# A change to a kernel

A Trainium2 kernel in Tile. Each change is traced through the code before it is run; then its result is given, and at the end why.

## The inputs

From the reference program:

~~~python
kernel_name = 'mk_xattn_ffn_d1_seqx_r4_f78b94'
~~~

The reference program's inputs, by name, type and shape:

~~~text
x: float32 [4, 512, 256]
ctx_1024: float32 [4, 1024, 256]
mask_BxS2_ik0: int32 [4, 1024]
L0_xattn_w_q: float32 [256, 256]
L0_xattn_w_k: float32 [256, 256]
L0_xattn_w_v: float32 [256, 256]
L0_xattn_w_o: float32 [256, 256]
L0_ffn_ln1_weight: float32 [256]
L0_ffn_ln1_bias: float32 [256]
L0_ffn_ln2_weight: float32 [256]
L0_ffn_ln2_bias: float32 [256]
L0_ffn_qkv_weight: float32 [384, 256]
L0_ffn_proj_weight: float32 [256, 256]
L0_ffn_router_weight: float32 [8, 256]
L0_ffn_moe_w1: float32 [8, 256, 512]
L0_ffn_moe_w2: float32 [8, 512, 256]
~~~

## The kernel

This version passes the check below. Parts that the changes do not touch are left out, as marked.

~~~python
from contextlib import ExitStack
import concourse.bass as bass
import concourse.tile as tile
from concourse import mybir
from concourse._compat import with_exitstack
F32 = mybir.dt.float32
I32 = mybir.dt.int32
AF = mybir.ActivationFunctionType
ALU = mybir.AluOpType
AX = mybir.AxisListType
PSUM = bass.MemoryType.PSUM
ENGINE = mybir.EngineType
P = 128
B, S, SK, D = 4, 512, 1024, 256
H, DK, KVH, REP = 16, 16, 4, 4
E, F = 8, 512
NQT = S // P
NKC = SK // P
NC = H // 4
KC = D // P
M = B * NC
EPS = 1e-5
SCALE = 0.25
MASKED = -40000.0
AHEAD = 10
FEW = 0.5
PAIRED = 8 * M - AHEAD
VRING = 12
KRING = 3
ROW = D + E + 1
TOKENS = B * S
FAR = 1.0e6
FIRST, SECOND, TILES, EARLY_ALL = 9, 17, 39, 14
SHARED = 2 * E * KC * F + FIRST * ROW + 2 * D + 2 * S + 3 * D
W1RING = 8
LISTS = (FIRST, SECOND - FIRST, TILES - SECOND)
ORDERED = {ENGINE.PE, ENGINE.Activation, ENGINE.DVE, ENGINE.Pool, ENGINE.SP}
C_ROPE = 0
C_FOLD = C_ROPE + SK
C_ID = C_FOLD + P
C_DEN = C_ID + P
C_SPREAD = C_DEN + NC * H
C_KROWS = C_SPREAD + NC * P
C_QROW = C_KROWS + P
C_MAXROW = C_QROW + P
C_RANK = C_MAXROW + P
C_END = C_RANK + E
class Plan:
    VECTOR = 2.0
    def __init__(self):
        self.pieces = []
    def add(
        self, cost, first, last, f, *args, behind=None, lag=1, also=None, vector=0, slack=0
    ):
        waits = [(n, l) for n, l in ((behind, lag), (also, 1)) if n is not None]
        self.pieces.append([cost, first, last, f, args, waits, None, vector, slack])
        return len(self.pieces) - 1
    def chain(self, first, last, pieces, behind=None, other=()):
        slack = last - first - sum(p[1] for p in pieces)
        at = first
# ... lines 61 to 76 left out
    def spread(self, start, end):
        steps = {T: [] for T in range(start, end)}
        left = sorted(range(len(self.pieces)), key=lambda n: (self.pieces[n][2], n))
        for T in range(start, end):
# ... lines 81 to 85 left out
            for n in list(left):
                cost, first, last, f, args, waits, _, vector, _ = self.pieces[n]
                done = [(self.pieces[k][6], lag) for k, lag in waits]
                if first > T or not all(d is not None and d + lag <= T for d, lag in done):
                    continue
                if last > T and cost and taken and taken + cost / 2 > rate:
                    continue
                if last > T and vector and taken_vector + vector > self.VECTOR:
                    continue
                self.pieces[n][6] = T
# ... lines 96 to 104 left out
    def length(T, cost, vector):
        if T < 0:
            return 0.1 * (cost + vector)
        own, vectors = (3.3, 2.5) if T < PAIRED else (2.2, 0.0)
        tensor = max(own + cost, 4.0 + 0.2 * cost if T < PAIRED else 0.0)
        late = max(vectors + vector - tensor, 0.0)
        return tensor + 0.7 * late + 0.1 * cost**2 + 0.05 * vector**2
    def level(self, start, end):
        cost, vector = dict.fromkeys(range(start, end), 0.0), dict.fromkeys(range(start, end), 0.0)
# ... lines 114 to 119 left out
        def change(T, sign, piece):
            c, v = sign * piece[0], sign * piece[7]
            return self.length(T, cost[T] + c, vector[T] + v) - self.length(T, cost[T], vector[T])
        moved = True
        while moved:
            moved = False
            for n, piece in enumerate(self.pieces):
# ... lines 127 to 130 left out
                for T in range(low, high + 1):
                    if T != at and change(T, 1, piece) < gain - 0.01:
                        gain, piece[6] = change(T, 1, piece), T
                if piece[6] != at:
# ... lines 135 to 161 left out
):
    nc = tc.nc
    keep = ctx.enter_context(tc.tile_pool(name="keep", bufs=1))
    k2 = ctx.enter_context(tc.tile_pool(name="k2", bufs=2))
    k3 = ctx.enter_context(tc.tile_pool(name="k3", bufs=3))
    psw = ctx.enter_context(tc.tile_pool(name="psw", bufs=4, space=PSUM))
    pss = ctx.enter_context(tc.tile_pool(name="pss", bufs=3, space=PSUM))
    pso = ctx.enter_context(tc.tile_pool(name="pso", bufs=1, space=PSUM))
    ahead = [False]
    def bank(name, maxima=False):
        if ahead[0] and not maxima:
            return pss.tile([P, 512], F32, tag="s", name=name)
        return psw.tile([P, 512], F32, tag="w", name=name)
    ident = keep.tile([P, P], F32, name="ident")
    rank = keep.tile([P, E], F32, name="rank")
    xt = keep.tile([P, B, NQT, D], F32, name="xt")
    wo_sb = keep.tile([P, KC, D], F32, name="wo_sb")
    qkv_sb = keep.tile([P, KC, 384], F32, name="qkv_sb")
    proj_sb = keep.tile([P, KC, D], F32, name="proj_sb")
    router_sb = keep.tile([P, KC, E], F32, name="router_sb")
    ln_sb = keep.tile([P, 4, KC], F32, name="ln_sb")
    power = keep.tile([P, 1], F32, name="power")
    shared = keep.tile([P, SHARED], F32, name="shared")
    given = [0]
    def part(n, size):
        at = [given[0] + size * i for i in range(n)]
        given[0] += n * size
        return [shared[:, a : a + size] for a in at]
    WEIGHTS = E * KC * F
    SLOT = H * 2 * DK
# ... lines 192 to 211 left out
    def turn(ring):
        n = turns[id(ring)] = turns.get(id(ring), -1) + 1
        return ring[n % len(ring)]
    nc.gpsimd.memset(power, -0.5)
    def power_of(v, n, tag, name):
        r = k2.tile([P, n], F32, tag=f"r{tag}", name=f"r{name}")
        nc.gpsimd.tensor_tensor(r, v, power.to_broadcast([P, n]), ALU.pow)
        return r
    def newton(v, r, n, tag, name):
        s = k2.tile([P, n], F32, tag=f"s{tag}", name=f"s{name}")
        nc.vector.scalar_tensor_tensor(s, v, -0.5, r, ALU.mult, ALU.mult)
        nc.vector.tensor_tensor(s, s, r, ALU.mult)
        nc.vector.scalar_tensor_tensor(r, s, 1.5, r, ALU.add, ALU.mult)
    def statistics(src, n, tag, name):
        st = k2.tile([P, n, 6], F32, tag=f"st{tag}", name=f"st{name}")
        mv = k2.tile([P, n, 2], F32, tag=f"mv{tag}", name=f"mv{name}")
        for i in range(n):
            nc.vector.bn_stats(st[:, i, :], src(i))
            nc.vector.bn_aggr(mv[:, i, :], st[:, i, :])
        return mv
# ... lines 232 to 250 left out
    def wide(name, tag="wide", bufs=2):
        return k2.tile([P, KC, 2 * P], F32, tag=tag, name=name, bufs=bufs)
    def numbers(name, pattern, base, per_partition=0):
        n = 1
        for _, count in pattern:
            n *= count
        i = k2.tile([P, 64], I32, tag="numbers", name=f"{name}_i", bufs=1)
        nc.gpsimd.iota(i[:, 0:n], pattern=pattern, base=base, channel_multiplier=per_partition)
        f = keep.tile([P, n], F32, name=name)
        nc.gpsimd.tensor_copy(f, i[:, 0:n])
        return f
    table = tc.dram_tile([E * TOKENS, ROW], F32, name="table")
    given_rows = [tc.dram_tile([2 * TOKENS, D], F32, name=f"given_rows{n}") for n in range(2)]
    filled, scattered, returned = [], [], ([], [])
    gate = keep.tile([P, B, NQT, 2], F32, name="gate")
    named = {}
    def prepare():
        named["token"] = numbers("token", [[P, B * NQT]], TOKENS, 1)
        zeros = named["zeros"] = keep.tile([P, ROW], F32, name="zeros")
        nc.gpsimd.memset(zeros, 0.0)
        nc.gpsimd.memset(zeros[:, ROW - 1 : ROW], FAR)
        ones = named["ones"] = keep.tile([P, P], F32, name="ones")
        nc.gpsimd.memset(ones, 1.0)
        before = named["before"] = keep.tile([P, P], F32, name="before")
        nc.gpsimd.affine_select(
            before, ones, pattern=[[1, P]], compare_op=ALU.is_gt, fill=0.0, base=0, channel_multiplier=-1
        )
        base0 = named["base0"] = numbers("base0", [[TOKENS, E]], 0)
        named["count"] = numbers("count", [[1, max(LISTS)]], 0)
        named["full"] = numbers("full", [[P, TOKENS // P]], P)
        base = named["base"] = keep.tile([P, E], F32, name="base")
        nc.gpsimd.tensor_copy(base, base0)
        earlier = named["earlier"] = keep.tile([P, E, E], F32, name="earlier")
# ... lines 284 to 289 left out
    def fill(e):
        filled.append(
            nc.sync.dma_start(
                out=table[e * TOKENS : (e + 1) * TOKENS, :].rearrange("(k p) w -> p k w", p=P),
                in_=named["zeros"].unsqueeze(1).to_broadcast([P, TOKENS // P, ROW]),
            )
        )
    def after(inst, others):
        for o in others:
            tc.add_manual_dep(
                inst.ins,
                o.ins.name,
                mybir.DependencyInfo(mybir.DependencyClass.Sync, mybir.DependencyReason.DATA),
                reason="rows of a table",
            )
    keys, values = {}, {}
    HALF = 2 * H
    def norms_of(b, h):
        n = f"n{b}_{h}"
        mv = statistics(lambda i: xt[:, b, 2 * h + i, :], 2, "n", n)
        v = k2.tile([P, 2, 2], F32, tag="vn", name=f"v{n}")
        nc.vector.tensor_scalar(v[:, 0, :], mv[:, :, 1], EPS, None, ALU.add)
        nc.vector.reciprocal(v[:, 1, :], v[:, 0, :])
        nc.vector.tensor_tensor(v[:, 1, :], v[:, 1, :], mv[:, :, 1], ALU.mult)
        nc.vector.tensor_scalar(v[:, 1, :], v[:, 1, :], EPS, None, ALU.add)
        flat = v.rearrange("p a t -> p (a t)")
        return mv, flat, power_of(flat, 4, "n", n)
    def norms_end(b, h, mv, flat, r):
        n = f"{b}_{h}"
        newton(flat, r, 4, "n", f"n{n}")
        both = k2.tile([P, 2], F32, tag="both", name=f"both{n}")
        back = k2.tile([P, 2], F32, tag="back", name=f"back{n}")
        minus = k2.tile([P, 2], F32, tag="minus2", name=f"minus2{n}")
        nc.vector.tensor_tensor(both, r[:, 0:2], r[:, 2:4], ALU.mult)
        nc.vector.tensor_tensor(back, flat[:, 2:4], r[:, 2:4], ALU.mult)
        nc.vector.scalar_tensor_tensor(minus, mv[:, :, 0], -1.0, both, ALU.mult, ALU.mult)
        return both, back, minus
    late = {}
    def products_of(name, b):
        if b < B - 1:
            return k2.tile([P, B - 1, HALF, DK], F32, tag="pr", name=name, bufs=1)
        return late["pool"].tile([P, B, HALF, DK], F32, tag="prlast", name=name, bufs=2)
    def of_half(shape, tag, n, last):
        if last:
            return late["pool"].tile(shape, F32, tag=f"{tag}last", name=f"{tag}{n}", bufs=2)
        return k2.tile(shape, F32, tag=tag, name=f"{tag}{n}", bufs=1)
    def half(b, h):
        n = f"{b}_{h}"
        last = b == B - 1
        mv, *rest = norms_of(b, h)
        yield "D2 G1.2"
        both, back, minus = norms_end(b, h, mv, *rest)
        t0 = 2 * h
        if last:
            yield "D1.1!"
        hn = k2.tile([P, 2, D], F32, tag="hn", name=f"hn{n}")
# ... lines 346 to 358 left out
        transposed(hT, lambda i: hn[:, i, :], f"psh{n}", 0)
        yield "P0.5 A1.1!"
        if h == 0:
            keys[b] = keep.tile([P, NQT, KVH * DK], F32, tag=f"keys{b}", name=f"keys{b}")
            values[b] = keep.tile([P, NQT, KVH * DK], F32, tag=f"values{b}", name=f"values{b}")
        q = of_half([P, 2, D], "q", n, last)
        for i in range(2):
            ps = bank(f"psq{n}_{i}")
            for c in range(KC):
                nc.tensor.matmul(
                    ps[:, :384],
                    hT[:, c, i * P : (i + 1) * P],
                    qkv_sb[:, c, :],
                    start=(c == 0),
                    stop=(c == KC - 1),
                )
            nc.scalar.copy(q[:, i, :], ps[:, :D])
            copy = nc.scalar.copy if last else nc.vector.tensor_copy
            copy(keys[b][:, t0 + i, :], ps[:, D : D + KVH * DK])
            copy(values[b][:, t0 + i, :], ps[:, D + KVH * DK : 384])
            yield "P1.3 A0.9!"
        def of_batch(kv, j):
            return (
                kv[j][:, t0 : t0 + 2, :]
                .rearrange("p t (k d) -> p (t k) d", d=DK)
                .unsqueeze(2)
                .to_broadcast([P, 2 * KVH, REP, DK])
            )
        def grouped(x):
            return x.rearrange("p (k r) d -> p k r d", r=REP)
        if b == 0:
            yield
            yield
            yield
            at = k2.tile([P, HALF, DK], F32, tag="at", name=f"at{n}", bufs=1)
            nc.gpsimd.tensor_copy(grouped(at), of_batch(values, 0))
            yield
        else:
            engine = nc.vector if last else nc.gpsimd
            pr = products_of(f"pr{n}", b)
            for j in range(b + 1):
                engine.tensor_tensor(
                    grouped(pr[:, j]),
                    grouped(q.rearrange("p i (h d) -> p (i h) d", d=DK)),
                    of_batch(keys, j),
                    ALU.mult,
                )
            yield "D2.8"
            sc = k2.tile([P, B, HALF], F32, tag="sc", name=f"sc{n}")[:, 0 : b + 1, :]
            top = k2.tile([P, HALF], F32, tag="top", name=f"top{n}")
            by_head = sc.rearrange("p j n -> p n j")
            over = [P, b + 1, HALF]
            nc.vector.tensor_reduce(sc, pr[:, 0 : b + 1], AX.X, ALU.add)
            nc.vector.tensor_reduce(top, by_head, AX.X, ALU.max)
            nc.vector.tensor_tensor(sc, sc, top.unsqueeze(1).to_broadcast(over), ALU.subtract)
            if last:
                yield "D3!"
            nc.scalar.activation(sc, sc, AF.Exp, scale=SCALE)
            yield "E0.3"
            nc.vector.tensor_reduce(top, by_head, AX.X, ALU.add)
            nc.vector.reciprocal(top, top)
            nc.vector.tensor_tensor(sc, sc, top.unsqueeze(1).to_broadcast(over), ALU.mult)
            yield "D1"
            engine = nc.vector if last or (b, h) == (2, 1) else nc.gpsimd
            at = k2.tile([P, HALF, DK], F32, tag="at", name=f"at{n}", bufs=1)
            pr = products_of(f"pv{n}", b)
            for j in range(b + 1):
                engine.tensor_tensor(
                    grouped(pr[:, j] if j else at),
                    of_batch(values, j),
                    sc[:, j, :]
                    .rearrange("p (k r) -> p k r", r=REP)
                    .unsqueeze(3)
                    .to_broadcast([P, 2 * KVH, REP, DK]),
                    ALU.mult,
                )
            if last:
                yield "D2.8"
            for j in range(1, b + 1):
                engine.tensor_tensor(at, at, pr[:, j], ALU.add)
            yield "D2.1!"
        aT = wide(f"aT{n}")
        rows_of = at.rearrange("p (i h) d -> p i (h d)", i=2)
        transposed(aT, lambda i: rows_of[:, i, :], f"psa{n}")
        yield "P0.5 A0.6!"
        h2 = k2.tile([P, 2, D], F32, tag="h2", name=f"h2{n}", bufs=1)
        for i in range(2):
            ps = bank(f"psp{n}_{i}")
            for c in range(KC):
                nc.tensor.matmul(
                    ps[:, 0:D],
                    aT[:, c, i * P : (i + 1) * P],
                    proj_sb[:, c, :],
                    start=(c == 0),
                    stop=(c == KC - 1),
                )
            nc.vector.scalar_tensor_tensor(
                h2[:, i, :], hn[:, i, :], back[:, i : i + 1], ps[:, 0:D], ALU.mult, ALU.add
            )
            yield "P0.9 D0.5"
        mv2 = statistics(lambda i: h2[:, i, :], 2, "m", f"m{n}")
        v = k2.tile([P, 2], F32, tag="vm", name=f"vm{n}")
        nc.vector.tensor_scalar(v, mv2[:, :, 1], EPS, None, ALU.add)
        r = power_of(v, 2, "m", f"m{n}")
        nc.gpsimd.tensor_tensor(xt[:, b, t0 : t0 + 2, :], xt[:, b, t0 : t0 + 2, :], h2, ALU.add)
        yield "D1.4 G0.8"
        newton(v, r, 2, "m", f"m{n}")
        rows = k2.tile([P, 2, ROW], F32, tag="rows", name=f"rows{n}")
        if last:
            away = k2.tile([P, 2], F32, tag="away", name=f"away{n}")
            nc.vector.scalar_tensor_tensor(away, mv2[:, :, 0], -1.0, r, ALU.mult, ALU.mult)
            yield "D0.8!"
        for i in range(2):
            of = slice(i, i + 1)
            if last:
                nc.scalar.activation(
                    rows[:, i, 0:D], h2[:, i, :], AF.Identity, bias=away[:, of], scale=r[:, of]
                )
            else:
                nc.vector.tensor_scalar(
                    rows[:, i, 0:D], h2[:, i, :], mv2[:, i, 0:1], r[:, of], ALU.subtract, ALU.mult
                )
        yield "A1.2!"
        xT = wide(f"xT{n}")
        transposed(xT, lambda i: rows[:, i, :], f"psx{n}", 2)
        yield "P0.5 A1.1!"
        ps = bank(f"psl{n}")
        for i in range(2):
            for c in range(KC):
                nc.tensor.matmul(
                    ps[:, i * E : (i + 1) * E],
                    xT[:, c, i * P : (i + 1) * P],
                    router_sb[:, c, :],
                    start=(c == 0),
                    stop=(c == KC - 1),
                )
        small = [P, 2, E]
        lg = k2.tile(small, F32, tag="lg", name=f"lg{n}")
        m = k2.tile([P, 2, 1], F32, tag="m", name=f"m{n}")
        lgs = ps[:, 0 : 2 * E].rearrange("p (i e) -> p i e", e=E)
        nc.vector.tensor_reduce(m, lgs, AX.X, ALU.max)
        nc.vector.tensor_tensor(lg, lgs, m.to_broadcast(small), ALU.subtract)
        if last:
            yield "P1 D0.4!"
        nc.scalar.activation(lg, lg, AF.Exp)
        yield "E0.3"
        nc.vector.tensor_reduce(m, lg, AX.X, ALU.add)
        nc.vector.reciprocal(m, m)
        nc.vector.tensor_tensor(lg, lg, m.to_broadcast(small), ALU.mult)
        cand = k2.tile(small, F32, tag="cand", name=f"cand{n}")
        left = k2.tile(small, F32, tag="left", name=f"left{n}")
        ranks = rank.unsqueeze(1).to_broadcast(small)
        picks = k2.tile([P, 2, 2, E], F32, tag="picks", name=f"picks{n}")
        def largest(dst, src, k):
            g = gate[:, b, t0 : t0 + 2, k : k + 1]
            nc.vector.tensor_reduce(gate[:, b, t0 : t0 + 2, k], src, AX.X, ALU.max)
            nc.vector.tensor_tensor(cand, src, g.to_broadcast(small), ALU.is_equal)
            nc.vector.tensor_tensor(cand, cand, ranks, ALU.mult)
            nc.vector.tensor_reduce(m, cand, AX.X, ALU.max)
            nc.vector.tensor_tensor(dst, cand, m.to_broadcast(small), ALU.is_equal)
        largest(picks[:, 0], lg, 0)
        yield "D1.7"
        nc.vector.scalar_tensor_tensor(left, picks[:, 0], -2.0, lg, ALU.mult, ALU.add)
        largest(picks[:, 1], left, 1)
        chosen = k2.tile(small, F32, tag="chosen", name=f"chosen{n}")
        nc.vector.tensor_tensor(chosen, picks[:, 0], picks[:, 1], ALU.add)
        nc.gpsimd.tensor_copy(rows[:, :, D : D + E], picks[:, 0])
        token = named["token"]
        nc.gpsimd.tensor_copy(rows[:, :, D + E], token[:, NQT * b + t0 : NQT * b + t0 + 2])
        yield "D1.5 G0.4!"
        base, before, ones = named["base"], named["before"], named["ones"]
        ps = bank(f"psr{n}")
        nc.tensor.matmul(ps[:, 0:E], before, chosen[:, 0, :], start=True, stop=True)
        nc.tensor.matmul(ps[:, E : 2 * E], before, chosen[:, 1, :], start=True, stop=False)
        nc.tensor.matmul(ps[:, E : 2 * E], ones, chosen[:, 0, :], start=False, stop=True)
        for i in range(2):
            nc.tensor.matmul(
                ps[:, 2 * E : 3 * E], ones, chosen[:, i, :], start=(i == 0), stop=(i == 1)
            )
        place = k2.tile(small, F32, tag="place", name=f"place{n}")
        nc.vector.tensor_tensor(
            place,
            ps[:, 0 : 2 * E].rearrange("p (i e) -> p i e", e=E),
            base.unsqueeze(1).to_broadcast(small),
            ALU.add,
        )
        nc.vector.tensor_tensor(base, ps[:, 2 * E : 3 * E], base, ALU.add)
        nc.vector.tensor_tensor(
            picks, picks, place.unsqueeze(1).to_broadcast([P, 2, 2, E]), ALU.mult
        )
        pos = k2.tile([P, 2, 2], F32, tag="pos", name=f"pos{n}")
        nc.vector.tensor_reduce(pos, picks, AX.X, ALU.add)
        index = k2.tile([P, 2, 2], I32, tag="index", name=f"index{n}")
        nc.vector.tensor_copy(index, pos)
        yield "P1.1 D1"
        for i in range(2):
            for k in range(2):
                scatter(index[:, k, i : i + 1], rows[:, i, :], scattered, "rows")
                if len(scattered) == 1:
                    after(scattered[0], filled)
            yield "G2.6"
    def scatter(index, rows, group, name):
        inst = nc.gpsimd.indirect_dma_start(
            out=table,
            out_offset=bass.IndirectOffsetOnAxis(ap=index, axis=0),
            in_=rows,
            in_offset=None,
            bounds_check=E * TOKENS - 1,
            oob_is_err=False,
        )
        tc.declare_no_dep(inst.ins, group=name, reason="each writes rows of its own")
        tc.add_to_no_dep_group(name, inst.ins)
        group.append(inst)
    PARTS = [
        (0, 1, 1.7), (0, 2, 1.9), (0.45, 1, 0), (1.3, 1, 0.4), (1.3, 1, 0.4), (0, 1, 0), (0, 2, 1.8),
        (0, 1, 0.8), (0, 1, 0), (0.45, 2, 0), (0.86, 1, 0.5), (0.86, 1, 0.5), (0, 1, 1.4),
        (0, 2, 1.3), (0.45, 1, 0), (0.9, 1, 0.4), (0, 1, 1.7), (0, 1, 1.6), (1.1, 1, 1), (0, 1, 0),
        (0, 1, 0),
    ]
    done = keep.tile([P, E], F32, name="done")
    nc.vector.memset(done, 0.0)
    planned = {}
    def in_tiles(dst, n, name):
        ge = k2.tile([P, E, TOKENS // P], F32, tag="sc", name=f"ge{name}")
        over = [P, E, TOKENS // P]
        nc.vector.tensor_tensor(
            ge,
            n.unsqueeze(2).to_broadcast(over),
            named["full"].unsqueeze(1).to_broadcast(over),
            ALU.is_ge,
        )
        nc.vector.tensor_reduce(dst, ge, AX.X, ALU.add)
    def rows_so_far(pool, more, name):
        n = pool.tile([P, E], F32, tag=f"ln{name}", name=f"ln{name}")
        nc.vector.scalar_tensor_tensor(
            n, named["base"], more, named["base0"], ALU.add, ALU.subtract
        )
        return n
    def plan_list(pool, T, name, last):
        base0, count, G = named["base0"], named["count"], 2 * E if last else E
        n = pool.tile([P, G], F32, tag=f"lh{name}", name=f"lh{name}")
        if last:
            start = late["start"]
            in_tiles(n[:, E:], rows_so_far(pool, P - 1.0, name), name)
            nc.vector.tensor_tensor(n[:, E:], n[:, E:], start[:, E:], ALU.subtract)
            nc.vector.tensor_tensor(n[:, 0:E], start[:, E:], start[:, 0:E], ALU.subtract)
            earlier = late["earlier"]
        else:
            start, earlier = done, named["earlier"]
            in_tiles(n, rows_so_far(pool, 0.0, name), name)
            nc.vector.tensor_tensor(n, n, done, ALU.subtract)
        pairs = pool.tile([P, G, G], F32, tag=f"pairs{G}", name=f"pairs{name}")
        nc.vector.tensor_tensor(pairs, earlier, n.unsqueeze(1).to_broadcast([P, G, G]), ALU.mult)
        excl = pool.tile([P, G], F32, tag=f"excl{G}", name=f"excl{name}")
        incl = pool.tile([P, G], F32, tag=f"incl{G}", name=f"incl{name}")
        nc.vector.tensor_reduce(excl, pairs, AX.X, ALU.add)
        nc.vector.tensor_tensor(incl, excl, n, ALU.add)
        yield "D2.2"
        end = pool.tile([P, 1], F32, tag=f"lend{name}", name=f"lend{name}")
        nc.vector.tensor_scalar(end, incl[:, G - 1 : G], -1.0, None, ALU.add)
        which = pool.tile([P, T], F32, tag=f"which{T}", name=f"which{name}")
        nc.vector.tensor_scalar(which, count[:, 0:T], end, None, ALU.min)
        past = pool.tile([P, T, G + 1], F32, tag=f"past{T}", name=f"past{name}")
        over = [P, T, G]
        nc.vector.memset(past[:, :, 0:1], 1.0)
        nc.vector.tensor_tensor(
            past[:, :, 1:],
            incl.unsqueeze(1).to_broadcast(over),
            which.unsqueeze(2).to_broadcast(over),
            ALU.is_le,
        )
        hot = pool.tile([P, T, G], F32, tag=f"hot{T}", name=f"hot{name}")
        nc.vector.tensor_tensor(hot, past[:, :, 0:G], past[:, :, 1:], ALU.subtract)
        v = pool.tile([P, G // E, E], F32, tag=f"lv{name}", name=f"lv{name}")
        flat = v.rearrange("p s e -> p (s e)")
        nc.vector.tensor_tensor(flat, start, excl, ALU.subtract)
        nc.vector.scalar_tensor_tensor(
            v,
            v,
            float(P),
            base0.unsqueeze(1).to_broadcast([P, G // E, E]),
            ALU.mult,
            ALU.add,
        )
        if not last:
            step = pool.tile([P, E], F32, tag=f"lstep{name}", name=f"lstep{name}")
            nc.vector.tensor_scalar(step, excl, -1.0, float(T), ALU.mult, ALU.add)
            nc.vector.tensor_scalar(step, step, 0.0, None, ALU.max)
            nc.vector.tensor_tensor(step, step, n, ALU.min)
            nc.vector.tensor_tensor(done, done, step, ALU.add)
        yield "D2.4"
        sums = pool.tile([P, 3, T], F32, tag=f"sums{T}", name=f"sums{name}")
        temp = pool.tile([P, T, G], F32, tag=f"temp{T}", name=f"temp{name}")
        nc.vector.tensor_tensor(temp, hot, flat.unsqueeze(1).to_broadcast(over), ALU.mult)
        nc.vector.tensor_reduce(sums[:, 0, :], temp, AX.X, ALU.add)
        nc.vector.scalar_tensor_tensor(
            sums[:, 0, :], which, float(P), sums[:, 0, :], ALU.mult, ALU.add
        )
        nc.vector.tensor_reduce(sums[:, 1, :], past[:, :, 1:], AX.X, ALU.add)
        if last:
            nc.vector.scalar_tensor_tensor(
                sums[:, 1, :], past[:, :, E], -float(E), sums[:, 1, :], ALU.mult, ALU.add
            )
        nc.vector.tensor_scalar(sums[:, 2, :], sums[:, 1, :], float(KC), None, ALU.mult)
        nc.vector.tensor_scalar(sums[:, 1, :], sums[:, 1, :], float(KC * F), None, ALU.mult)
        at = pool.tile([P, 3, T], I32, tag=f"list{T}", name=f"list{name}")
        nc.vector.tensor_copy(at, sums)
        beyond = None
        if last:
            beyond = pool.tile([P, T], F32, tag="beyond", name=f"beyond{name}")
            nc.vector.tensor_scalar(
                beyond, count[:, 0:T], end, FAR, ALU.is_gt, ALU.mult
            )
            nc.vector.tensor_tensor(hot[:, :, 0:E], hot[:, :, 0:E], hot[:, :, E:], ALU.add)
        planned[name] = hot[:, :, 0:E], at, beyond
        yield "D2"
    tiles, lists, number = [], {}, {}
    def memory_of(name, what, shape, kind):
        return (keep if name == "a" else late["pool"]).tile(
            shape, kind, tag=f"{what}{name}", name=f"{what}{name}"
        )
    def load_list(name, T, memory):
        hot, at, beyond = planned["c" if name == "d" else name]
        at0 = FIRST if name == "d" else 0
        of = slice(at0, at0 + T)
        rows = memory.rearrange("p (t w) -> p t w", w=ROW)
        first, end = {"a": (0, 16), "b": (16, 24), "c": (24, 32), "d": (0, 0)}[name]
        for i in range(T):
            n = at0 + i
            tiles.append((name, i, rows[:, i, :], at[0:1, 1, n : n + 1], at[0:1, 2, n : n + 1]))
            others_ = scattered[first:end] if i == 0 else ()
            unloaded.append((name, i, rows[:, i, :], at[0:1, 0, n : n + 1], others_))
        number[name] = memory_of(name, "number", [P, T, 1], I32)
        load_tiles()
        lists[name] = rows, hot[:, of, :], None if beyond is None else beyond[:, of]
    def gates(name, i0, i1):
        rows, hot, beyond = lists[name]
        while any(u[0] == name and u[1] < i1 for u in unloaded):
            load_row()
        of = slice(i0, i1)
        T = i1 - i0
        g8 = k2.tile([P, LISTS[2] - FIRST, E], F32, tag="g8", name=f"g8{name}{i0}", bufs=1)[:, 0:T, :]
        to = k2.tile([P, LISTS[2] - FIRST], F32, tag="to", name=f"to{name}{i0}", bufs=1)[:, 0:T]
        nc.vector.tensor_tensor(g8, rows[:, of, D : D + E], hot[:, of, :], ALU.mult)
        nc.vector.tensor_reduce(to, g8, AX.X, ALU.add)
        nc.vector.scalar_tensor_tensor(
            to, to, -float(TOKENS), rows[:, of, D + E], ALU.mult, ALU.add
        )
        if beyond is not None:
            nc.vector.tensor_tensor(to, to, beyond[:, of], ALU.add)
        nc.vector.tensor_copy(number[name][:, of, 0], to)
    w1_of, unloaded = [], []
    used = [0]
    def load_row():
        name, _, rows, at, others_ = unloaded.pop(0)
        row = nc.sync.value_load(at, min_val=0, max_val=E * TOKENS - P)
        inst = nc.sync.dma_start(out=rows, in_=table[bass.ds(row, P), :])
        after(inst, others_)
    def load_tiles():
        while len(w1_of) < len(tiles) and len(w1_of) < used[0] + W1RING - (used[0] > 0):
            name, i = tiles[len(w1_of)][0:2]
            for _ in range(1 if name != "d" and i < 4 else 2):
                if unloaded:
                    load_row()
            expert = nc.sync.value_load(tiles[len(w1_of)][4], min_val=0, max_val=(E - 1) * KC)
            w1_of.append(turn(w1_ring).rearrange("p (c f) -> p c f", f=F))
            nc.sync.dma_start(
                out=w1_of[-1],
                in_=moe_w1.rearrange("e (c p) f -> p (e c) f", p=P)[:, bass.ds(expert, KC), :],
            )
    def load_w2(e):
        n = KC * F
        nc.sync.dma_start(
            out=w2_sb[:, e * n : (e + 1) * n].rearrange("p (c f) -> p c f", f=D),
            in_=moe_w2[e].rearrange("(c p) f -> p c f", p=P),
        )
    tc_order = tc.manual_schedule(engines=ORDERED)
    ctx.enter_context(tc_order)
    on, onT, oraw = {}, {}, {}
    def squares(dst, src):
        nc.vector.transpose(dst, src)
    def divide(m):
        b, g = divmod(m, NC)
        c, i = divmod(g, 2)
        if g == 0:
            onT[b] = keep.tile([P, KC, S], F32, tag="onT", name=f"onT{b}")
        if i == 0:
            on[b, c] = keep.tile([P, S], F32, tag="on", name=f"on{b}_{c}")
        o = oraw[m].rearrange("p (q d) -> p q d", d=2 * DK)
        rec = k2.tile([P, S // 32], F32, tag="rec", name=f"rec{m}")
        nc.vector.reciprocal(rec, o[:, :, DK])
        nc.vector.tensor_tensor(
            on[b, c].rearrange("p (q i d) -> p q i d", i=2, d=DK)[:, :, i, :],
            o[:, :, 0:DK],
            rec.unsqueeze(2).to_broadcast([P, S // 32, DK]),
            ALU.mult,
        )
        if i:
            squares(onT[b][:, c, :], on[b, c])
    def project_o(b, t):
        ps = bank(f"psp{b}_{t}")
        for c in range(KC):
            nc.tensor.matmul(
                ps[:, 0:D],
                onT[b][:, c, t * P : (t + 1) * P],
                wo_sb[:, c, :],
                start=(c == 0),
                stop=(c == KC - 1),
            )
        nc.vector.tensor_tensor(xt[:, b, t, :], ps[:, 0:D], xt[:, b, t, :], ALU.add)
    halves = {(b, h): half(b, h) for b in range(B) for h in range(2)}
    with ExitStack() as actx:
        a1 = actx.enter_context(tc.tile_pool(name="a1", bufs=1))
        a2 = actx.enter_context(tc.tile_pool(name="a2", bufs=2))
        wk_sb, wq_sb, wv_sb = (w.rearrange("p (c m) -> p c m", c=KC) for w in w_ring)
        mask_sb = xn_all[0 : B * NKC, 0:P].bitcast(I32)
        kT = [
            kT_even.rearrange("p (g m) -> p g m", g=NC),
            a1.tile([P, NC, SK], F32, name="kT_odd"),
        ]
        rope = kT[1][0 : 2 * DK, 0, :]
        wkp = kT[1][:, 1, :].rearrange("p (c g m) -> p c g m", c=KC, g=NC)
        wqp = kT[1][:, 2, :].rearrange("p (c g m) -> p c g m", c=KC, g=NC)
        ctx_sb = {}
        def load_ctx(b, h):
            ctx_sb[b, h] = turn(ctx_ring).rearrange("p (c s) -> p c s", c=KC)
            nc.sync.dma_start(
                out=ctx_sb[b, h],
                in_=ctxT[b].rearrange("(c p) s -> p c s", p=P)[:, :, h * 512 : (h + 1) * 512],
            )
# ... lines 789 to 809 left out
        def heads(x):
            return x.rearrange("p (h d) -> p h d", d=2 * DK)
        vaug_first = a1.tile([P, NKC, SLOT], F32, name="vaug")
# ... lines 813 to 825 left out
        kept = a1.tile([P, B * NKC], F32, name="kept")
        nc.vector.tensor_copy(kept, ps[:, 0 : B * NKC])
        lost = a1.tile([P, B * NKC], F32, name="lost")
# ... lines 829 to 841 left out
            def over(x):
                return x.unsqueeze(1).to_broadcast([P, H, x.shape[-1]])
# ... lines 844 to 853 left out
        def mask_batch(b):
            kfac[b] = turn(kfac_ring).rearrange("p (k d) -> p k d", d=2 * DK)
            nc.gpsimd.tensor_tensor(
                kfac[b],
                fac,
                kept[:, b * NKC : (b + 1) * NKC].unsqueeze(2).to_broadcast([P, NKC, 2 * DK]),
                ALU.mult,
            )
        def context(b, kc, c):
            h, i = divmod(kc, 4)
            return ctx_sb[b, h][:, c, i * P : (i + 1) * P]
        def unpaired(w, c):
            return w[:, c].rearrange("p g (j s d) -> p (g j) s d", s=2, d=DK)[:, :, 0, :]
        def project_k(b, kc):
# ... lines 868 to 881 left out
            spot = spots[kc] if b == 0 else kaug[n % KRING]
            engine = nc.vector if b == 0 and kc in (1, 3) else nc.gpsimd
            rotate(engine, spot[:, :, 0:DK], ks, kfac[b][:, kc, :])
            engine.tensor_copy(
                spot[:, :, DK + 1], lost[:, n : n + 1].to_broadcast([P, H])
            )
        def transpose_k(b, kc):
            ps = bank(f"pskt{b}_{kc}")
            spot = spots[kc] if b == 0 else kaug[(b * NKC + kc) % KRING]
            for g in range(NC):
                nc.tensor.transpose(
                    ps[:, g * P : (g + 1) * P],
                    spot[:, 4 * g : 4 * g + 4, :].rearrange("p j d -> p (j d)"),
                    ident,
                )
            nc.scalar.copy(
                kT[b % 2][:, :, kc * P : (kc + 1) * P], ps.rearrange("p (g m) -> p g m", m=P)
            )
# ... lines 900 to 913 left out
        def statistics_x(b, h):
            n = f"x{b}_{h}"
            mv = statistics(lambda i: xt[:, b, 2 * h + i, :], 2, "x", n)
            v = k2.tile([P, 2], F32, tag="vx", name=f"v{n}")
            minus = k2.tile([P, 2], F32, tag="minus", name=f"minus{n}")
            nc.vector.tensor_scalar(v, mv[:, :, 1], EPS, None, ALU.add)
            nc.vector.tensor_scalar(minus, mv[:, :, 0], -1.0, None, ALU.mult)
            xstat[b, h] = minus, v, power_of(v, 2, "x", n)
# ... lines 922 to 935 left out
        def transpose_x(b, h):
            xnT[b, h] = xnT_all.rearrange("p (c m) -> p c m", c=KC)
            transposed(xnT[b, h], lambda i: xn[b, h][:, i, :], f"psx{b}_{h}")
        def project_q(b, t):
# ... lines 940 to 952 left out
            nc.scalar.copy(qs, ps[:, 0:D].rearrange("p (h d) -> p h d", d=DK))
            engine = nc.vector if b == 0 and t in (1, 2) else nc.gpsimd
            rotate(engine, qaug[b % 2][:, t, :, 0:DK], qs, fac[:, t, :])
        q1, q2, mx, av, ex = {}, {}, {}, {}, {}
        def transpose_q(m, with_maximum):
            b, g = divmod(m, NC)
            name = f"qt{1 + with_maximum}_{m}"
            q = a2.tile([P, S], F32, tag="q2", name=name) if with_maximum else turn(q1_ring)
# ... lines 961 to 972 left out
        def maximum(m, c, j):
            b, g = divmod(m, NC)
            t, h = divmod(c, 2) if m else (c % NQT, c // NQT)
            if m not in mx:
                mx[m] = a2.tile([P, NQT, 4, 2], F32, tag="mx", name=f"mx{m}")
# ... lines 978 to 987 left out
        def maxima_done(m):
            b, g = divmod(m, NC)
            nc.vector.tensor_reduce(
                qaug[b % 2][:, :, 4 * g : 4 * g + 4, DK], mx[m], AX.X, ALU.max, negate=True
            )
        def numerators(m, kc, j, own=True):
# ... lines 994 to 996 left out
            ps = pss.tile([P, 512], F32, tag="s", name=name) if own else bank(name)
# ... lines 998 to 1004 left out
            ex[m, kc, j] = a2.tile([P, S], F32, tag="ex", name=f"ex{m}_{kc}_{j}", bufs=8)
            nc.scalar.activation(ex[m, kc, j], ps, AF.Exp, scale=SCALE)
        def products(m, kc, first, end):
            b, g = divmod(m, NC)
            if kc == 0 and first == 0:
                av[m] = pso.tile([P, S], F32, tag="av", name=f"av{m}")
            for j in range(4):
                x = ex.pop((m, kc, j)) if end == S else ex[m, kc, j]
                over = slice(first, end)
                nc.tensor.matmul(
# ... lines 1015 to 1017 left out
                    start=(kc == 0),
                    stop=(kc == NKC - 1 and end == S),
                )
            if kc == NKC - 1 and end == S:
                oraw[m] = k2.tile([P, S], F32, tag="oraw", name=f"oraw{m}", bufs=1)
                squares(oraw[m], av[m])
        def compact(dst, src):
            for c in range(KC):
                nc.gpsimd.tensor_copy(
                    dst[:, c].rearrange("p (h d) -> p h d", d=DK), unpaired(src, c)
                )
        plan = Plan()
        START, END = -AHEAD, 8 * M + 1
# ... lines 1031 to 1043 left out
        for b in range(B):
# ... lines 1045 to 1096 left out
            for kc in range(NKC):
# ... lines 1098 to 1101 left out
                k = projected[kc] if b else None
                if kc == 3 and b + 1 < B:
                    plan.add(0, start, 32 * b + 2, load_ctx, b + 1, 1, behind=p, lag=0, also=k)
                if kc == 7 and b + 2 < B:
                    plan.add(0, start, 32 * b + 6, load_ctx, b + 2, 0, behind=p, lag=0, also=k)
            if b == B - 1:
# ... lines 1108 to 1175 left out
        def others_memory():
            compact(wk_sb, wkp)
            compact(wq_sb, wqp)
            for v in vaug[NKC:]:
                nc.gpsimd.memset(v[:, :, DK:], 1.0)
            nc.gpsimd.memset(qaug[1][:, :, :, DK:], 0.0)
            nc.gpsimd.memset(qaug[1][:, :, :, DK + 1 : DK + 2], 1.0)
# ... lines 1183 to 1192 left out
        for T in range(START, END):
# ... lines 1194 to 1202 left out
            for half_ in range(2 if m < M else 0):
                for i in range(2):
                    if T >= 0:
                        maximum(m, c, 2 * i + half_)
                    if T < 0 and half_ == 0:
                        maximum(m, c, 2 * i)
                        maximum(m, c, 2 * i + 1)
                    if n >= 0:
                        numerators(n, kc, 2 * i + 1 - half_)
                if T >= 1:
                    if plan.cost[T] < FEW and T % 8 != 1:
                        products(*divmod(T - 1, 8), half_ * S // 2, (half_ + 1) * S // 2)
                    elif half_ == 0:
                        products(*divmod(T - 1, 8), 0, S)
            if m < M and c == 7:
                maxima_done(m)
            for f, args in steps.get(T, ()):
                f(*args)
    epool = ctx.enter_context(tc.tile_pool(name="experts", bufs=1))
    late["pool"] = epool
    earlier = late["earlier"] = epool.tile([P, 2 * E, 2 * E], F32, name="earlier2")
    nc.gpsimd.memset(earlier, 1.0)
# ... lines 1225 to 1233 left out
    start = late["start"] = epool.tile([P, 2 * E], F32, name="start")
# ... lines 1235 to 1249 left out
    def expert_up(k, part):
        if part == 0:
            ps_of[k] = pss.tile([P, F], F32, tag="s", name=f"psu{k}")
# ... lines 1253 to 1267 left out
    def expert_down(k, c):
        if c == 0:
            weights_of[k] = nc.tensor.value_load(tiles[k][3], min_val=0, max_val=(E - 1) * KC * F)
            ps_of[k] = pso.tile([P, 512], F32, tag="av", name=f"psy{k}")[:, 0:D]
# ... lines 1272 to 1284 left out
        for n in range(0 if k < early else 1, 1 if k < SECOND else 2):
            inst = nc.gpsimd.indirect_dma_start(
# ... lines 1287 to 1289 left out
                in_offset=None,
                bounds_check=2 * TOKENS - 1,
                oob_is_err=False,
            )
# ... lines 1294 to 1297 left out
    def final(b):
        y = epool.tile([P, 2, NQT, D], F32, tag="prlast", name=f"y{b}", bufs=2)
        table_of, last = given_rows[b == B - 1], b == B - 1
        many = 1 if last else 2
        for t in range(0, NQT, many):
            for k in range(2):
                row = k * TOKENS + b * S + t * P
                inst = (nc.scalar if last and k else nc.sync).dma_start(
                    out=y[:, k, t : t + many, :],
                    in_=table_of[row : row + many * P, :].rearrange("(t p) d -> p t d", p=P),
                )
                if t == 0 and b in (0, B - 1) and (last or k == 0):
                    after(inst, returned[b == B - 1])
        yield "G4"
        for t in range(NQT):
# ... lines 1313 to 1316 left out
            if (t + 1) % many == 0:
                of = slice(t + 1 - many, t + 1)
                (nc.scalar if last and t % 2 else nc.sync).dma_start(
                    out=out[b].rearrange("(t p) d -> p t d", p=P)[:, of, :], in_=y[:, 1, of, :]
                )
                yield "D1.6"
    early = SECOND + EARLY_ALL
    ENDS = {"a": (FIRST,), "b": (LISTS[1],), "c": (2, 5, FIRST), "d": (4, 8, LISTS[2] - FIRST)}
    def second():
        yield from halves[2, 0]
        yield from halves[2, 1]
        yield from plan_list(epool, LISTS[1], "b", False)
        load_list("b", LISTS[1], epool.tile([P, LISTS[1] * ROW], F32, name="rows_b"))
        in_tiles(start[:, E:], rows_so_far(epool, P - 1.0, "till"), "till")
        nc.vector.tensor_copy(start[:, 0:E], done)
    def third():
        divide(M - 1)
        yield "D2.1!"
        for h in range(2):
            for t in (2 * h, 2 * h + 1):
                project_o(B - 1, t)
            yield "P1.7 D0.5!"
            begin(halves[B - 1, h], "c")
    def last_list():
        yield from plan_list(epool, LISTS[2], "c", True)
        load_list("c", FIRST, rows_a)
        rest = LISTS[2] - FIRST
        load_list("d", rest, epool.tile([P, rest * ROW], F32, name="rows_d"))
    def finals():
        for b in range(B - 1):
            yield from final(b)
    clock = dict.fromkeys("PADG", 0.0)
    HOP, EARLY, LOAD = 0.15, 2.5, 1.3
    going = {}
    def passed(work):
        at = clock["P"]
# ... lines 1353 to 1364 left out
    def begin(work, name=None):
        going[work] = clock["P"], name
    def others():
        for work in sorted(going, key=lambda w: going[w][1] == "b"):
            while work in going and going[work][0] <= clock["P"]:
                name = going[work][1]
                done = next(work, None)
                if done is None:
                    del going[work]
                    if name == "c" and not any(n == "c" for _, n in going.values()):
                        begin(last_list())
                else:
                    going[work] = passed(done), name
    PIECES = (
# ... lines 1379 to 1381 left out
        (2, expert_down, (0,), "P0.9"),
        (2, expert_down, (1,), "P0.9 A0.5 G1.3"),
    )
    begin(third())
# ... lines 1386 to 1388 left out
    while going or n < len(tiles) + 2:
        if n < len(tiles) or not going:
            for behind, piece, args, work in PIECES:
# ... lines 1392 to 1397 left out
                starts = (0,) + ENDS[name]
                if piece is expert_x and i in starts:
                    gates(name, i, starts[starts.index(i) + 1])
                if piece is expert_down and args == (1,) and k == early - 1:
                    begin(finals())
                others()
# ... lines 1404 to 1432 left out
def _paired(w):
    import numpy as np
    v = w.reshape(NC, 4, DK // 2, 2, D)
    return np.ascontiguousarray(
        np.stack([v, v[:, :, :, ::-1]], 2).reshape(NC, P, D).transpose(2, 0, 1)
    )
# ... lines 1439 to 1462 left out
def kernel(**inputs):
# ... lines 1464 to 1468 left out
    for name, a in _laid_out(inputs).items():
        a = np.ascontiguousarray(a)
        arrays[f"in_{name}_dram"] = a
        args.append(
            nc.dram_tensor(
# ... lines 1474 to 1476 left out
    args.append(nc.dram_tensor("out_0_dram", (B, S, D), F32, kind="ExternalOutput").ap())
# ... lines 1478 to 1482 left out
~~~

## The check

Each version is built for the chip and then run in the instruction-level simulator with its race detector on. The run must end, and the outputs must be finite and agree with the reference within bounds. A version can fail by a data race, a semaphore race, a deadlock, NaN or inf, wrong values, a read of memory that it has not written, or a refusal by the build. The simulator fills memory that was never written with NaN and refuses most reads of bytes that still belong to an earlier tile. Tile gives a tile its slot at its first write; tiles of one tag take their slots in the order in which the code first writes them, while other ready work may be reordered; a deadlock over slots is found when the kernel is built.

## Change 1, to the kernel above

~~~diff
--- before.py
+++ after.py
@@ -556,7 +556,9 @@
                 scatter(index[:, k, i : i + 1], rows[:, i, :], scattered, "rows")
                 if len(scattered) == 1:
                     after(scattered[0], filled)
-            yield "G2.6"
+                if k == 0 and (b, h) >= (2, 1):
+                    yield "G1.3!"
+            yield "G1.3!" if (b, h) >= (2, 1) else "G2.6"
     def scatter(index, rows, group, name):
         inst = nc.gpsimd.indirect_dma_start(
             out=table,
@@ -579,7 +581,8 @@
     nc.vector.memset(done, 0.0)
     planned = {}
     def in_tiles(dst, n, name):
-        ge = k2.tile([P, E, TOKENS // P], F32, tag="sc", name=f"ge{name}")
+        pool = k2 if name == "a" else late["pool"]
+        ge = pool.tile([P, E, TOKENS // P], F32, tag="sc" if name == "a" else "ge", name=f"ge{name}")
         over = [P, E, TOKENS // P]
         nc.vector.tensor_tensor(
             ge,
~~~

### Trace

1. Hunk 1 alters the tail of `half`. For (b, h) of (2,1), (3,0) and (3,1), each scatter is followed by its own `yield "G1.3!"`, in place of one `yield "G2.6"` per pair. It touches the `scattered` order and the lives of `rows` and `index` (tags of `k2`, two slots each).
   Hunk 2 alters `in_tiles`. For any name but "a", `ge` comes from `late["pool"]` under tag "ge" instead of from `k2` under tag "sc".

2. Hunk 1, loop by hand. For (2,1): i=0, k=0 scatters, then yields; k=1 scatters, and the outer yield follows; i=1 repeats this. That is four scatters and four yields, where two yields stood before. For (0,0) to (2,0) the test is false, and the conditional expression gives "G2.6" twice, as before. The scatter arguments are unchanged: `index[:, k, i : i + 1]` and `rows[:, i, :]`.

3. Does an extra yield upset a driver that counts parts? `PARTS` has 21 entries, which suits the earlier yield count. Halves of b = 0 and 1 keep that count. Halves (2,0) and (2,1) are exhausted by `yield from halves[2, 0]` and `yield from halves[2, 1]`, and (3,h) by `next(work, None)` until it returns None. None of these counts parts. How far the plan advances (2,0) or (2,1) lies in omitted lines; any remainder is drained by `second`.

4. Is the new string legal for `passed`? Its body is left out. The forms "D3!" and "D1.5 G0.4!" already go through it, and the clock has key G, so "G1.3!" has the same grammar.

5. Are the dependencies of the lists intact? List "a" takes `scattered[0:16]`, four halves of four. List "b" takes 16 to 24, list "c" 24 to 32. `load_list("b", ...)` comes in `second` after both generators are drained, so the eight scatters of batch 2 exist by then. `last_list` begins only when no "c" work remains, so both halves of batch 3 are drained. Swaps between (3,0) and (3,1) stay within 24 to 32.

6. Could a scatter of (3,0) slip in among those of (2,1), or its `base` update precede `rows_so_far` of "b"? That would make 16 to 24 the wrong instructions, and could put batch-3 rows in a "b" tile. (3,0) starts only after `divide(M - 1)` and two `project_o` calls, then needs norms, transposes, qkv, scores, values, the projection and the router: about twenty yields. The tail of (2,1) gains two yields at the same total of G time. How far (2,1) has come by then depends on the omitted plan lines and `passed`. The printed lines show no overtaking, and this remains the main open margin.

7. Slots: `rows` has two slots and three late claimants, (2,1), (3,0), (3,1). With `tc.manual_schedule`, a deadlock would need (3,1) to write `rows` in the code before the last scatter of (2,1). (3,1) begins after a further yield in `third`, so it is later than (3,0) in step 6, and the same margin covers it. `index` is written later still in a half.

8. Hunk 2: is `late["pool"]` set before its first use? `late["pool"] = epool` comes right after the attention loop. "b" and "till" are called in `second` with `epool` already in hand, "c" in `last_list`. The name "a" belongs to the earlier phase and keeps `k2` with "sc". The key therefore exists.

9. Is one slot enough for "ge"? The pool has `bufs=1`. Each `ge` is written whole by one `is_ge` and read by the next `tensor_reduce`, both on VectorE, with no yield between. The claims run "b", "till", "c", each finished before the next. Tile adds the ordering. The inputs `n` and `named["full"]` are written earlier.

10. "sc" loses claimants only: the halves' tile of 4 × 32 floats remains, and "a"'s 8 × 16 floats is the same 512 bytes. Fewer tiles in a two-slot ring add no wait on a later tile.

11. Space: `epool` grows by 8 × 16 × 4 = 512 bytes per partition. The total is not formed here; the growth is small.

12. Weighing: no fault is certain on the printed lines. The riskiest access is the table load of list "b" behind `scattered[16:24]`; `yield from halves[2, 1]` ahead of `load_list("b", ...)` orders it, given the head start of (2,1) over (3,0). Lesser risks are 512 bytes of space and a `rows` slot cycle. The forecast is a pass.

Verdict before the run: it passes the check (chance of passing: 79 in 100).

### Result

The version passed the check. It also gave the right result on a Trainium2 chip.

## Why change 1 passed

A near version deadlocked:

~~~text
DeadlockException: Deadlock detected!
Tile getill_7439 (needed by I-7440, InstTensorTensor from kernel.py::586) is waiting for a slot of tag 'sc' of pool 'k2' (bufs=2); all of that tag's slots are held by sc3_0_7277, sc3_1_7309.
If the tiles on a line above must be live at the same time, raise bufs= for their tag or give some of them another tag.
  line 1480, in kernel: with tile.TileContext(nc) as tc:
~~~

From that version to this one:

~~~diff
--- before.py
+++ after.py
@@ -582,5 +582,6 @@
     planned = {}
     def in_tiles(dst, n, name):
-        ge = k2.tile([P, E, TOKENS // P], F32, tag="sc", name=f"ge{name}")
+        pool = k2 if name == "a" else late["pool"]
+        ge = pool.tile([P, E, TOKENS // P], F32, tag="sc" if name == "a" else "ge", name=f"ge{name}")
         over = [P, E, TOKENS // P]
         nc.vector.tensor_tensor(
~~~

The place most exposed is the `ge` tile of `in_tiles`, through its slot. `second` runs interleaved with the batch-3 halves, and those halves keep an `sc` tile of `k2` across several yields: from the first `tensor_reduce` on `sc` to the products that multiply by `sc[:, j, :]`, all on VectorE when `last` is true, except the `Exp` on ScalarE. With hunk 1, (2,1) scatters in four steps instead of two.

In the near version `ge` still shared the tag. Its message has `getill_7439`, needed by I-7440, waiting for tag 'sc' (bufs=2) while `sc3_0_7277` and `sc3_1_7309` hold both slots. VectorE is in `ORDERED`. The remaining readers of those tiles therefore likely come behind the `is_ge` in its order, so no slot can be freed.

The line `pool = k2 if name == "a" else late["pool"]`, with tag "ge", removes that wait. Only "b", "till" and "c" use the new slot, each written and then read by the next VectorE instruction with no yield between. One slot is enough.

The old kernel also shared "sc". It likely passed because "till" was reached before both batch-3 tiles were held; `passed`, which sets that pace, is left out. The slot rule comes from the message.

The trace in hindsight. The outcome was reached without the deciding danger. Steps 9 and 10 close the place: one slot is enough for "ge", and "sc" "loses claimants only". But neither asks whether "till" on the old tag would meet two live tiles, and step 12 ranks the table load of list "b" first and leaves "sc" out of its risks. Four yields against two, 4 × 32 floats and 8 × 16 floats at 512 bytes each, and about twenty yields (22 printed before the `base` update) all recount. Steps 4 and 6 rested on `passed`, step 11 on a pool total that was not formed, step 3 partly on omitted plan lines. The result settles the string's form, the space, the `rows` slots and the list order for this version.

To carry over. When added yields shift interleaved generators under a manual schedule, check each tag they share for a tile whose claim can fall between another generator's write and last read on the same engine. A tile written and read with no yield between is safe with one slot of its own.
